# A change to a kernel

A Trainium2 kernel in raw Bass. Each change is traced through the code before it is run; then its result is given, and at the end why.

## The inputs

From the reference program:

~~~python
kernel_name = 'mk_vit_tower_cls_d1_tok_img1024_r4_1d1ebd'
~~~

The reference program's inputs, by name, type and shape:

~~~text
x: float32 [32, 256, 256, 1]
cls_tok: float32 [1, 1, 256]
L0_tok_Wa: float32 [1024, 1]
L0_tok_ba: float32 [1]
L0_tok_Wd1: float32 [3072, 3]
L0_tok_bd1: float32 [3]
L0_tok_Wd2: float32 [12288, 3]
L0_tok_bd2: float32 [3]
L0_tok_Wd3: float32 [49152, 3]
L0_tok_bd3: float32 [3]
L0_attn_w_qkv: float32 [256, 16, 192]
L0_attn_b_qkv: float32 [16, 192]
L0_attn_w_out: float32 [16, 64, 256]
L0_attn_b_out: float32 [256]
L0_ffn_w_gate: float32 [1024, 256]
L0_ffn_w_up: float32 [1024, 256]
L0_ffn_w_down: float32 [256, 1024]
~~~

## The kernel

This version passes the check below. Parts that the changes do not touch are left out, as marked.

~~~python
from contextlib import ExitStack
import concourse.bass as bass
from concourse import mybir
ALU = mybir.AluOpType
ACT = mybir.ActivationFunctionType
AX = mybir.AxisListType
F32 = mybir.dt.float32
F16 = mybir.dt.float16
P = 128
IMAGES, SIDE = 32, 256
HEADS, DH = 16, 64
INNER = 1024
T = SIDE // P
KC = SIDE // P
PAIRS = HEADS // 2
# ... lines 16 to 19 left out
WSCALE = 64.0
# ... lines 21 to 23 left out
TP_RING, PTR_RING = 4, 2
COS_ON_POOL = list(range(8))
QK_GROUPS = 8
GROUPS = [0, 4, 1, 5, 2, 6, 3, 7]
BEFORE_SYN = 5
BANDS, OPS, TERMS, BLOCK = 10, 4, 3, 8
FACTORS = OPS * TERMS
# ... lines 31 to 34 left out
class Chain:
# ... lines 36 to 42 left out
    def settle(self):
        self.eng.wait_ge(self.sem, self.base + self.n)
# ... lines 45 to 51 left out
def vit_layer(nc, x, cls_tok, Wa, ba, Wd1, bd1, Wd2, bd2, Wd3, bd3, w_qkv, b_qkv, w_out, b_out,
              w_gate, w_up, w_down, c_cos, c_sin, c_rel, c_mask, c_row, c_avg, c_eye, out):
    with ExitStack() as ctx:
        def sb(name, shape, dt=F32):
            return ctx.enter_context(nc.sbuf_tensor(name, shape, dt))
        def sem(name):
            return ctx.enter_context(nc.semaphore(name))
        cos = sb("cos", [P, SIDE])
        sin = sb("sin", [P, SIDE])
# ... lines 61 to 64 left out
        ones = sb("ones", [P, P])
# ... lines 66 to 70 left out
        wo_h, wo_l = half_view(5120, 1024, PAIRS), half_view(6144, 1024, PAIRS)
# ... lines 72 to 90 left out
        wsc = sb("wsc", [P, 16])
# ... lines 92 to 112 left out
        rq = sb("rq", [P, 2, 2, SIDE])
        rot = sb("rot", [P, 2, 2, SIDE])
# ... lines 115 to 152 left out
        rawo = carve(PAIRS * SIDE).rearrange("p (j n) -> p j n", j=PAIRS)
# ... lines 154 to 174 left out
        psum = [ctx.enter_context(nc.psum_tensor(f"bank{i}", [P, 512], F32)) for i in range(8)]
# ... lines 176 to 180 left out
        z_ready, ez_ready, spread_gates, bcast_ready, ops_ready = sem("z_ready"), sem("ez_ready"), sem("spread_gates"), sem("bcast_ready"), sem("ops_ready")
        fill_done, cls_var, cls_rstd, cls_normed = sem("fill_done"), sem("cls_var"), sem("cls_rstd"), sem("cls_normed")
        spread_ready, spread_copied, abs_ready, cls_turned = sem("spread_ready"), sem("spread_copied"), sem("abs_ready"), sem("cls_turned")
        xct_ready, mean_ready, cls_kv, vcls_ready, ob_ready = sem("xct_ready"), sem("mean_ready"), sem("cls_kv"), sem("vcls_ready"), sem("ob_ready")
        w_hi, tern_ready, turned, turned_copied = sem("w_hi"), sem("tern_ready"), sem("turned"), sem("turned_copied")
        ff_done, w_split, wo_split, ob_copied = sem("ff_done"), sem("w_split"), sem("wo_split"), sem("ob_copied")
# ... lines 187 to 194 left out
        qk_ready, rq_ready, t1_done, t2_ready, qk_done = sem("qk_ready"), sem("rq_ready"), sem("t1_done"), sem("t2_ready"), sem("qk_done")
        rot_done = [sem("rot_done0"), sem("rot_done1")]
        pcos_done = sem("pcos_done")
# ... lines 198 to 207 left out
        def image(i):
            return 0 <= i < IMAGES
# ... lines 210 to 213 left out
        def rope_out(par, g):
            if g < 4:
                return qt[par][:, 2 * g:2 * g + 2, :].rearrange("p j (t n) -> p j t n", t=T)
            first = kt[par][:, 2 * g - 8:2 * g - 6, 0:P]
            return bass.AP(first.tensor, first.offset, [first.ap[0], first.ap[1], [W0, T], [1, P]])
        def wait_cos(eng, b, g):
# ... lines 220 to 222 left out
            eng.wait_ge(pcos_done if on_pool else t1_done, len(groups) * (b - 1) + done)
        def weight_parts(wqk, wv, k):
            n = HEADS * DH
            for dst, q in ((wqk[:, k, 0:n], 0), (wqk[:, k, n:2 * n], 1)):
                dst = dst.rearrange("p (h i two) -> p two h i", h=HEADS, two=2)
# ... lines 228 to 232 left out
        def _(sp):
# ... lines 234 to 238 left out
            sp.dma_start(clsb, cls_tok[0, 0:1, :].broadcast_to([P, SIDE])).then_inc(const_in, 16)
            for dst, src in ((eye[:, :], c_eye), (rel, c_rel), (mask, c_mask), (avg[:, :, :], c_avg)):
                sp.dma_start(dst, src).then_inc(const_in, 16)
# ... lines 242 to 244 left out
            def load_x(a):
                src = x[a].rearrange("(t p) c o -> p t (c o)", p=P)
                fence(sp)
                sp.dma_start(xin[:, :, :], src).then_inc(x_in, 16)
# ... lines 249 to 253 left out
            for k, b in enumerate((bd1, bd2, bd3)):
                sp.dma_start(gbias[:, 3 * k:3 * k + 3], b.unsqueeze(0).broadcast_to([P, 3])).then_inc(late_in, 16)
            sp.dma_start(gbias[:, 9:10], ba.unsqueeze(0).broadcast_to([P, 1])).then_inc(late_in, 16)
            sp.wait_ge(z_done, 2)
            sp.dma_start(raw[:, 0], w_qkv[0:P]).then_inc(raw_in[0], 16)
            for two in range(2):
                lanes = slice(two * DH, (two + 1) * DH)
                for q in range(2):
                    sp.dma_start(bqk_in[lanes, q * PAIRS:(q + 1) * PAIRS],
# ... lines 263 to 266 left out
            sp.dma_start(rawo, w_out.rearrange("(j a) d m -> (a d) j m", a=2)).then_inc(rawo_in, 16)
            sp.dma_start(bo_row, b_out.unsqueeze(0)).then_inc(late_in, 16)
            for dst, src in ((cos, c_cos), (sin, c_sin)):
                for two in range(2):
                    for turn in range(2):
                        at = two * DH + turn * 32
                        sp.dma_start(dst[two * DH + turn:(two + 1) * DH:2, :], src[at:at + 32, :]).then_inc(late_in, 16)
# ... lines 274 to 278 left out
            def rotate(b, g):
                if not image(b):
                    return
                sp.wait_ge(rq_ready, 8 * b + g + 1)
                fence(sp)
                if g >= 2 or not isinstance(b, int) or b > 0:
                    sp.wait_ge(qk_done, 8 * b + g - 1)
                fence(sp)
                for q in range(2):
                    sp.dma_start(rot[q::2, g % 2], rq[1 - q::2, g % 2]).then_inc(rot_done[g % 2], 16)
            def move(c):
# ... lines 290 to 295 stand in the diff
                fence(sp)
                sp.dma_start(hr2[:, c % 2, :], hr[:, c % 2, :]).then_inc(hr_moved, 16)
            def load(a):
                if not image(a):
# ... lines 300 to 315 left out
            def step(s):
                rotate(s - 1, 3)
                rotate(s - 1, 4)
                load(s + 1)
                rotate(s - 1, 5)
                rotate(s - 1, 6)
                rotate(s - 1, 7)
                store(s - 3, 1)
                rotate(s, 0)
                rotate(s, 1)
                rotate(s, 2)
# ... lines 327 to 333 left out
        def _(pool):
            pool.memset(ones[:, :], 1.0).then_inc(fill_done, 1)
            pool.memset(negh[:, :], -0.5).then_inc(fill_done, 1)
            pool.memset(magic[:, :], MAGIC).then_inc(fill_done, 1)
            pool.memset(round_to[:, :], ROUND).then_inc(fill_done, 1)
            pool.memset(half_zero[:, :], -HALF_ZERO).then_inc(fill_done, 1)
            pool.wait_ge(fill_done, 2)
            pool.wait_ge(cls_var, 1)
            pool.tensor_tensor(rstd[:, 0:1], ve[:, 0:1], negh[:, :], ALU.pow).then_inc(cls_rstd, 1)
            def first_operators():
                pool.wait_ge(x_in, 16)
                pool.tensor_tensor(s1[:, :, :], xin[:, :, 0::2], xin[:, :, 1::2], ALU.add).then_inc(coeffs, 1)
                pool.wait_ge(coeffs, 1)
                pool.tensor_tensor(s2[:, :, :], s1[:, :, 0::2], s1[:, :, 1::2], ALU.add).then_inc(coeffs, 1)
                pool.wait_ge(coeffs, 2)
                pool.tensor_tensor(s3[:, :, :], s2[:, :, 0::2], s2[:, :, 1::2], ALU.add).then_inc(coeffs, 1)
                pool.wait_ge(coeffs, 3)
                pool.wait_ge(const_in, 16 * 5)
                pool.wait_ge(ops_ready, 1)
                pool.tensor_tensor(rowop[:, :, :].rearrange("p o (b r) -> p o b r", r=BLOCK),
                                   ops[:, 0, :, :].unsqueeze(2).broadcast_to([P, OPS, P // BLOCK, BLOCK]),
                                   avg[:, 2, :].rearrange("p (b r) -> p b r", r=BLOCK).unsqueeze(1).broadcast_to([P, OPS, P // BLOCK, BLOCK]), ALU.mult).then_inc(rowop_ready, 1)
            def row_operators(a):
                if not image(a) or a == 0:
                    return
                pool.wait_ge(ops_ready, 2 if a <= 16 else 3)
# ... lines 360 to 363 left out
                pool.tensor_tensor(s1[:, :, :], xin[:, :, 0::2], xin[:, :, 1::2], ALU.add).then_inc(coeffs, 1)
                pool.wait_ge(coeffs, 3 * a + 2)
                pool.tensor_tensor(rowop[:, :, :].rearrange("p o (b r) -> p o b r", r=BLOCK),
                                   op_now[:, :, :].unsqueeze(2).broadcast_to([P, OPS, P // BLOCK, BLOCK]),
                                   avg[:, 2, :].rearrange("p (b r) -> p b r", r=BLOCK).unsqueeze(1).broadcast_to([P, OPS, P // BLOCK, BLOCK]), ALU.mult)
# ... lines 369 to 399 stand in the diff
                    return
                if a >= 2:
                    pool.wait_ge(hr_moved, 16 * (a - 1))
                elif a == 0:
                    pool.wait_ge(ob_copied, 1)
                obb = ob[:, :].unsqueeze(1).broadcast_to([P, T, SIDE])
                pool.wait_ge(h_ready, a + 1)
# ... lines 407 to 412 stand in the diff
                rotate(s + 1, 2)
                row_operators(s + 2)
                token_rstd(s)
                rotate(s + 1, 3)
                rotate(s + 1, 4)
                rotate(s + 1, 5)
                image_rstd(s + 2)
                rotate(s + 1, 6)
                rotate(s + 1, 7)
# ... lines 422 to 425 left out
        def _(act):
            def identity(dst, src, **kw):
                return act.activation(dst, src, ACT.Identity, **kw)
            def exps(c, h):
                if not image(c):
# ... lines 431 to 437 left out
            def weights_hi(c, h):
                if not image(c):
# ... lines 440 to 445 left out
            def attended_hi(c, g):
                if not image(c):
                    return
                u = at_use(c, g)
                if c:
                    act.wait_ge(op_ready, c)
# ... lines 452 to 458 stand in the diff
                    ins = identity(xt_h[:, kc, :], b_bank[:, kc * SIDE:(kc + 1) * SIDE], bias=neg_cls[:, kc:kc + 1])
                ins.then_inc(xth_done, 1)
            def inner_out(e, t):
                if not block(e):
# ... lines 463 to 465 left out
                    act.wait_ge(down_ready, 2 * e + t)
                identity(q2t[:, :, :].rearrange("p j n -> p (j n)"), g_bank[:, :].bitcast(F16), bias=half_zero[:, 0:1]).then_inc(q2t_done, 1)
            def tokens_out(e):
                if not block(e):
# ... lines 470 to 477 stand in the diff
                    wait_cos(act, b, g - 2)
                    act.wait_ge(rot_done[g % 2], 128 * b + 32 * (g // 2))
                if g == 0 and b == 0:
                    act.wait_ge(cls_turned_in, 16 * 4)
                at = 2 * GROUPS[g]
                q_scale = 1.0 / WSCALE / (3 * DH) ** 0.5 if at < PAIRS else 1.0 / WSCALE
                identity(rq[:, g % 2, 0], b_bank[:, 0:SIDE], bias=bqk[:, at:at + 1], scale=q_scale)
                ins = identity(rq[:, g % 2, 1], b_bank[:, SIDE:512], bias=bqk[:, at + 1:at + 2], scale=q_scale)
                ins.then_inc(rq_ready, 1)
            def values_hi(b, v):
                if not image(b):
                    return
# ... lines 490 to 496 stand in the diff
                    act.wait_ge(h_ready, a)
                act.activation(pair_sum[:, :, :].rearrange("p t n -> p (t n)"), u_bank[:, 0:SIDE], ACT.Copy).then_inc(coarse_out_done, 1)
            def round_tokens(e):
                if not block(e):
# ... lines 501 to 519 left out
            for p in range(6):
                act.wait_ge(spread_ready, 2 * p + 1)
                act.activation(lo_of_pair[p], psum[2 * p % 8][:, 0:3 * (128 >> p // 2)], ACT.Copy).then_inc(lo_copied, 1)
            act.wait_ge(z_done, 2)
            for k in range(KC):
                act.wait_ge(raw_in[k], 16)
                for dst, src in weight_parts(wqk_h, wv_h, k):
                    act.activation(dst, src, ACT.Copy, scale=WSCALE).then_inc(w_hi, 1)
# ... lines 528 to 544 stand in the diff
                exps(s, 2)
                to_rotate(s + 1, 1)
                weights_hi(s, 0)
                round_inner(s - 1, 1)
                to_rotate(s + 1, 2)
# ... lines 550 to 557 left out
                to_rotate(s + 1, 3)
# ... lines 559 to 561 left out
                to_rotate(s + 1, 4)
                weights_hi(s, 5)
                coarse_out(s + 2)
# ... lines 565 to 567 left out
                to_rotate(s + 1, 5)
# ... lines 569 to 572 left out
                to_rotate(s + 1, 6)
# ... lines 574 to 576 left out
                to_rotate(s + 1, 7)
# ... lines 578 to 596 left out
                input_hi(s + 2)
# ... lines 598 to 601 left out
                to_rotate(s + 2, 0)
# ... lines 603 to 605 left out
        def _(pe):
            def split3(dst, lhs, rhs, start, stop, parts=((0, 0), (0, 1), (1, 0))):
                for n, (l, r) in enumerate(parts):
                    ins = pe.matmul(dst, lhs[l], rhs[r], start=start and n == 0, stop=stop and n == len(parts) - 1)
# ... lines 610 to 612 left out
            for lvl, (w, n) in enumerate(((rd3, 128), (rd2, 64), (rd1, 32))):
                plus, minus = row[2 * lvl], row[2 * lvl + 1]
                for t in range(T):
# ... lines 616 to 620 left out
                    for lohi in range(2):
                        bank = psum[(2 * pair + lohi) % 8][:, 0:3 * n]
                        if lohi == 0:
                            ins = pe.matmul(bank, minus[0:n, rows], w[0:n, 0, :], start=True, stop=True)
                        else:
                            pe.matmul(bank, plus[0:n, rows], w[0:n, 1, :], start=True, stop=False)
                            ins = pe.matmul(bank, minus[0:n, rows], w[0:n, 2, :], start=False, stop=True)
# ... lines 628 to 630 left out
            for t in range(T):
                pe.matmul(psum[4 + t][:, 0:32], row[4][0:32, t * P:(t + 1) * P], rda[0:32, :], start=True, stop=True).then_inc(spread_ready, 1)
# ... lines 633 to 635 left out
            for k in range(KC):
                ins = pe.transpose(psum[0][:, k * P:(k + 1) * P], xn2[:, 0, k * P:(k + 1) * P], eye[:, :])
            ins.then_inc(cls_turned, 1)
            zbank = psum[7][0:Z_ROWS, 0:IMAGES * Z_COLS]
            for q in range(4):
                pe.wait_ge(xs_in[q], 16)
                for j in range(P // Z_COLS):
# ... lines 643 to 653 stand in the diff
                pe.wait_ge(tern_ready, w + 1)
                for k in range(2):
# ... lines 656 to 662 stand in the diff
                        else:
                            jj, m = 4 * k + j // 2, j % 2
                            src = tern[w][:, m * INNER + jj * P:m * INNER + (jj + 1) * P]
                        ins = pe.transpose(bank[:, j * P:(j + 1) * P], src, eye16[:, :])
                    ins.then_inc(turned, 1)
            def cls_part(bank, parts, pairs):
                for j in pairs:
                    for q in parts:
                        for two in range(2):
                            for k in range(KC):
                                ins = pe.matmul(bank[two * DH:(two + 1) * DH, q * PAIRS + j:q * PAIRS + j + 1], raw[:, k, 2 * j + two, q * DH:(q + 1) * DH], xct[:, k, 0:1],
                                                start=k == 0, stop=k == KC - 1)
                ins.then_inc(cls_kv, 1)
# ... lines 676 to 684 stand in the diff
            cls_part(psum[4], (0, 1), range(0, 4))
# ... lines 686 to 692 stand in the diff
                    return
                par = c % 2
                if j % 2 == 0:
                    pe.wait_ge(qk_done, 8 * c + j + 2)
# ... lines 697 to 699 left out
                for half, bank in zip(halves, s_bank):
                    pe.matmul(bank[:, 0:W0], qt[par][half, j, 0:P], kt[par][half, j, 0:W0], start=True, stop=True)
                for half, bank in zip(halves, s_bank):
                    pe.matmul(bank[:, W0:SCOLS], qt[par][half, j, P:SIDE], kt[par][half, j, :], start=True, stop=True).then_inc(s_ready, 1)
            def transposes(c, h):
                if not image(c):
# ... lines 706 to 714 left out
            def out_transposes(c, g):
                if not image(c):
# ... lines 717 to 724 left out
            def values(c, h):
                if not image(c):
# ... lines 727 to 734 left out
                for t in range(T):
                    dst = o_bank[:, t * SIDE + (h % 4) * DH:t * SIDE + (h % 4 + 1) * DH]
                    blocks = [(0, 0)] if t == 0 else [(1, 0), (2, 1)]
                    for n, (pb, kb) in enumerate(blocks):
                        ins = split3(dst, (ptr_h[:, h % PTR_RING, pb, :], ptr_l[:, h % PTR_RING, pb, :]),
                                     (vh[par][:, kb, feat], vl[par][:, kb, feat]), n == 0, n == len(blocks) - 1)
                ins.then_inc(pv_done, 1)
            def turn_input(a):
                if not image(a) or begun and a == 0:
# ... lines 744 to 751 left out
            def synthesise(a):
                if not image(a) or begun and a == 0:
                    return
                if a:
                    pe.wait_ge(rq_ready, 8 * (a - 1) + BEFORE_SYN)
                pe.wait_ge(rowop_ready, a + 1)
                pe.matmul(b_bank[:, :], rowop[:, 0, :], xin[:, :, :].rearrange("p t n -> p (t n)"), start=True, stop=True).then_inc(syn_ready, 1)
            def coarse(a):
                if not image(a) or begun and a == 0:
# ... lines 761 to 764 left out
                for o, (src, n) in enumerate(((s1, 128), (s2, 64), (s3, 32))):
                    rhs = src[:, :, :].rearrange("p t n -> p (t n)")
                    if o > 0:
                        rhs = rhs.unsqueeze(2).broadcast_to([P, T * n, 128 // n])
# ... lines 769 to 775 stand in the diff
                if g == 0:
                    pe.wait_ge(xtl_done, b + 1)
                elif g == BEFORE_SYN and image(b + 1):
                    pe.wait_ge(h_ready, b + 2)
                else:
                    pe.wait_ge(rq_ready, 8 * b + g)
                for i in range(2):
                    chunk = slice((2 * GROUPS[g] + i) * P, (2 * GROUPS[g] + i + 1) * P)
                    for kc in range(KC):
                        ins = split3(b_bank[:, i * SIDE:(i + 1) * SIDE], (wqk_h[:, kc, chunk], wqk_l[:, kc, chunk]),
                                     (xt_h[:, kc, :], xt_l[:, kc, :]), kc == 0, kc == KC - 1)
                ins.then_inc(qk_ready, 1)
            def project_v(b, v):
                if not image(b):
# ... lines 790 to 792 left out
                if v == 0:
                    pe.wait_ge(rq_ready, 8 * b + 8)
# ... lines 795 to 801 left out
            def turn_tokens(e):
# ... lines 803 to 806 left out
                if image(e + 2):
                    pe.wait_ge(coarse_out_done, e + 3)
                pe.wait_ge(xq_ready, e + 1)
                for kc in range(KC):
                    for t in range(T):
                        at = kc * SIDE + t * P
                        ins = pe.transpose(u_bank[:, :].bitcast(F16)[:, at:at + P], xq[:, t, kc * P:(kc + 1) * P], eye16[:, :])
                ins.then_inc(xqt_ready, 1)
            def attention_out(e, p):
                if not image(e - 1):
                    return
                t, j0, j1 = OP_PARTS[p]
                if (e, p) == (1, 0):
                    pe.wait_ge(wo_split, 1)
# ... lines 821 to 825 left out
                for j in range(j0, j1):
                    ins = split3(g_bank[:, t * SIDE:(t + 1) * SIDE], (at_h[:, t, j, :], at_l[:, t, j, :]),
                                 (wo_h[:, j, :], wo_l[:, j, :]), j == 0, j == PAIRS - 1)
                if p == 2:
                    ins.then_inc(op_ready, 1)
            def gate_up(e, n):
# ... lines 832 to 834 left out
                if (e, n) == (0, 0):
                    pe.wait_ge(turned_copied, 6)
                pe.wait_ge(xqt_done, e + 1)
                for bank, read, ready, base in ((g_bank, gate_done, g_ready, 0), (u_bank, gu_done, up_ready, INNER)):
                    if n >= 1:
                        pe.wait_ge(read, 4 * e + n)
                    if n == 3 and bank is g_bank:
                        pe.wait_ge(q2t_done, 2 * e + 1)
                    for kc in range(KC):
                        ins = pe.matmul(bank[:, :], xqt[:, kc, t * P:(t + 1) * P],
# ... lines 845 to 855 left out
            def turn_inner(e, t):
                if not block(e):
                    return
                pe.wait_ge(gate_done, 4 * e + 3 + t)
                pe.wait_ge(round_done, 2 * e + t + 1)
                for j in range(INNER // P):
                    ins = pe.transpose(g_bank[:, :].bitcast(F16)[:, j * P:(j + 1) * P], q2[t][:, j * P:(j + 1) * P], eye16[:, :])
# ... lines 863 to 878 stand in the diff
                down(s - 2, 1)
                out_transposes(s - 2, 3)
                values(s - 1, 0)
                values(s - 1, 1)
# ... lines 883 to 886 left out
                project(s, 3)
# ... lines 888 to 891 left out
                project(s, 4)
# ... lines 893 to 900 left out
                project(s, 5)
# ... lines 902 to 904 left out
                project(s, 6)
# ... lines 906 to 908 left out
                project(s, 7)
# ... lines 910 to 951 left out
        def _(dve):
            ts, tt, stt = dve.tensor_scalar, dve.tensor_tensor, dve.scalar_tensor_tensor
            prep_chain = Chain(dve, prep, 0)
# ... lines 955 to 985 left out
            def spread_factors():
                tt(spread_out.rearrange("p (b f) -> p b f", f=FACTORS), gs[rows, 26:26 + FACTORS].unsqueeze(1).broadcast_to([IMAGES, IMAGES, FACTORS]),
                   eye[rows, rows].unsqueeze(2).broadcast_to([IMAGES, IMAGES, FACTORS]), ALU.mult).then_inc(spread_gates, 1)
# ... lines 989 to 1010 left out
            def image_operators(i, n):
                part = terms[:, 0:n * FACTORS * BLOCK]
                link(tt(part.rearrange("p (b k r) -> p b k r", k=FACTORS, r=BLOCK),
                        fac[:, i * FACTORS:(i + n) * FACTORS].rearrange("p (b k) -> p b k", k=FACTORS).unsqueeze(3).broadcast_to([P, n, FACTORS, BLOCK]),
                        pats[:, :, :].unsqueeze(1).broadcast_to([P, n, FACTORS, BLOCK]), ALU.mult))
                dve.tensor_reduce(ops[:, i:i + n, :, :].rearrange("p b o r -> p (b o) r"), part.rearrange("p (b k r) -> p b r k", k=TERMS, r=BLOCK), AX.X, ALU.add).then_inc(ops_ready, 1)
            def ternary(k, part):
                w = (rawg, rawu, rawd)[k]
                if part == 0:
                    link(ts(w, w, wsc[:, 6 + k:7 + k], 1.0, ALU.mult, ALU.min))
                elif part == 1:
                    link(ts(w, w, -1.0, MAGIC, ALU.max, ALU.add))
                else:
                    ts(tern[k], w, -MAGIC, None, ALU.add).then_inc(tern_ready, 1)
            def weights_split(k, parts):
                both = list(zip(weight_parts(wqk_l, wv_l, k), weight_parts(wqk_h, wv_h, k)))
                for i in parts:
                    (dst, src), (hi, _) = both[i]
                    dve.wait_ge(w_hi, 5 * k + i + 1)
                    mark(stt(dst, src, WSCALE, hi, ALU.mult, ALU.subtract))
# ... lines 1031 to 1033 left out
            ts(ve[:, 0:1], mv[:, 0, 1:2], 1e-5, None, ALU.add).then_inc(cls_var, 1)
            mark(dve.tensor_copy(eye16[:, :], eye[:, :]))
            for p in range(6):
# ... lines 1037 to 1041 left out
                dst = gmap[:, t, :, band].rearrange("p (c two r) o -> p c two r o", two=2, r=rep)
                lo = lo_of_pair[p].rearrange("p (c o) -> p c o", o=3).unsqueeze(2).broadcast_to([P, n, rep, 3])
                hi = psum[(2 * p + 1) % 8][:, 0:3 * n].rearrange("p (c o) -> p c o", o=3).unsqueeze(2).broadcast_to([P, n, rep, 3])
                tt(dst[:, :, 0], lo, hi, ALU.add)
                tt(dst[:, :, 1], lo, hi, ALU.subtract).then_inc(gmap_ready, 1)
                if p == 1:
                    dve.wait_ge(cls_rstd, 1)
                    ts(xn2[:, 0, :], clsb, mv[:, 0, 0:1], rstd[:, 0:1], ALU.subtract, ALU.mult).then_inc(cls_normed, 1)
            for t in range(T):
                dve.wait_ge(spread_ready, 13 + t)
                dve.tensor_copy(gmap[:, t, :, 9].rearrange("p (c r) -> p c r", r=8),
                                psum[4 + t][:, 0:32].unsqueeze(2).broadcast_to([P, 32, 8])).then_inc(gmap_ready, 1)
            for h in range(HEADS):
                slope = 2.0 ** (-0.5 * (h + 1)) * 8.0
                mark(stt(bias[:, h, :], rel, slope, mask, ALU.mult, ALU.add))
            dve.wait_ge(cls_turned, 1)
            for k in range(KC):
                mark(ts(neg_cls[:, k:k + 1], psum[0][:, k * P:k * P + 1], -1.0, None, ALU.mult))
            dve.tensor_copy(rot[:, 0, 0, :], psum[0][:, 0:KC * P]).then_inc(xct_ready, 1)
            square = eye[0:Z_ROWS, 0:Z_ROWS]
            mark(dve.tensor_reduce(diag[0:Z_ROWS, :], square.rearrange("p (c o) -> p c o", o=BANDS), AX.X, ALU.add))
            link(dve.tensor_reduce(pick[0:Z_ROWS, :], square.rearrange("p (c o) -> p o c", o=BANDS), AX.X, ALU.add))
            row_patterns()
            dve.wait_ge(ff_in, 16 * 3)
            for k, w in enumerate((rawg, rawu, rawd)):
                dve.tensor_reduce(wsc[:, k:k + 1], w, AX.X, ALU.add, apply_absolute_value=True).then_inc(abs_ready, 1)
            dve.wait_ge(cls_turned, 2)
            mean = wsc[:, 3:6]
            ts(mean, psum[1][:, 0:3], 1.0 / (INNER * SIDE), 1e-5, ALU.mult, ALU.max).then_inc(mean_ready, 1)
            dve.wait_ge(mean_ready, 1)
            link(dve.reciprocal(wsc[:, 6:9], mean))
# ... lines 1073 to 1093 stand in the diff
            for k in range(KC):
                weights_split(k, range(4))
            dve.wait_ge(cls_kv, 2)
            dve.wait_ge(bias_in, 16 * 6)
            mark(tt(bqk_in[:, 0:PAIRS], psum[4][:, 0:PAIRS], bqk_in[:, 0:PAIRS], ALU.add))
            tt(bqk_in[:, PAIRS:2 * PAIRS], psum[4][:, PAIRS:2 * PAIRS], bqk_in[:, PAIRS:2 * PAIRS], ALU.add).then_inc(cls_added, 1)
            prep_chain.settle()
            ts(bqk_in[:, 0:PAIRS], bqk_in[:, 0:PAIRS], (3 * DH) ** -0.5, None, ALU.mult).then_inc(cls_added, 1)
            ca, ce = Chain(dve, chain_a, CHAIN_A), Chain(dve, chain_e, CHAIN_E)
            begun = False
            def evict_scores(c, h):
                if not image(c):
# ... lines 1106 to 1111 left out
                r, bank = tp[:, h % TP_RING], s_bank[h % 2]
                for t in range(T):
                    cols = slice(0, W0) if t == 0 else slice(W0, SCOLS)
                    b = bias[:, h, W0:2 * W0] if t == 0 else bias[:, h, 0:KW]
                    dve.tensor_tensor_reduce(r[:, cols], bank[:, cols], b, -1.0, 3.0e38, ALU.add, ALU.min,
                                             nm[:, t, h:h + 1]).then_inc(t_done, 1)
            def weights_lo(c, h):
                if not image(c):
# ... lines 1120 to 1122 left out
                tt(ptr_l[:, h % PTR_RING], pt_bank[u % 2][:, 0:3 * P].rearrange("p (b n) -> p b n", b=3), ptr_h[:, h % PTR_RING], ALU.subtract).then_inc(pt_free, 1)
            def attended_lo(c, g):
                if not image(c):
# ... lines 1126 to 1129 left out
                tt(at_l[:, :, feat, :], pt_bank[u % 2][:, :].rearrange("p (t j n) -> p t j n", t=T, j=2), at_h[:, :, feat, :], ALU.subtract).then_inc(pt_free, 1)
            def reciprocals(c, g):
                if not image(c):
# ... lines 1133 to 1137 left out
            def normalise(c, g):
                if not image(c):
                    return
                dve.wait_ge(rinv_ready, 4 * c + g + 1)
                dve.wait_ge(pv_done, 16 * c + 4 * g + 4)
                n = 4 * c + g - 2
                if n >= 0:
# ... lines 1145 to 1150 stand in the diff
                chain.settle()
                fence(dve)
                for t in range(T):
                    chain.mark(dve.bn_aggr(agg[:, t, :], stats[:, t, :]))
                chain.settle()
                ts(shifted[:, :], agg[:, :, 1], 1e-5, None, ALU.add).then_inc(ready, 1)
            def centre_tokens(ep):
                for t in range(T):
                    ce.mark(ts(xn2[:, t, :], h2[:, ep, t, :], mv2[:, t, 0:1], 0.0, ALU.subtract, ALU.max, accum_out=es[:, 8 + t:9 + t]))
                ce.settle()
                ce.link(dve.tensor_reduce(es[:, 0:2], xn2[:, :, :], AX.X, ALU.max, apply_absolute_value=True))
            def token_scales(e):
# ... lines 1163 to 1167 left out
                ce.settle()
# ... lines 1169 to 1171 left out
                for t in range(T):
                    ts(es[:, 6 + t:7 + t], es[:, t:t + 1], wsc[:, 9:10], None, ALU.mult).then_inc(hscale_ready, 1)
                for t in range(T):
                    ce.mark(ts(es[:, 10 + t:11 + t], es[:, t:t + 1], es[:, t:t + 1], wsc[:, 12:13], ALU.mult, ALU.mult))
                ce.settle()
            def output(e, t):
# ... lines 1178 to 1182 left out
                stt(h2[:, ep, t, :], (u_bank, g_bank)[t][:, 0:SIDE], es[:, 20 + t:21 + t], h2[:, ep, t, :], ALU.mult, ALU.add).then_inc(out_ready, 1)
            def inner_scale(e, t):
# ... lines 1185 to 1188 left out
                ts(es[:, 20 + t:21 + t], peak, wsc[:, 11:12], None, ALU.mult).then_inc(oscale_ready, 1)
            def residual(e):
# ... lines 1191 to 1196 left out
                dst = h2[:, ep]
                if e == 0:
                    for t in range(T):
                        ins = tt(dst[:, t, :], clsb, ob[:, :], ALU.add)
                    ins.then_inc(h2_done, 1)
                    dve.wait_ge(h2_done, 1)
                else:
                    dve.wait_ge(op_ready, e)
                    dve.wait_ge(hr_moved, 16 * e)
                    stt(dst, g_bank[:, :].rearrange("p (t n) -> p t n", t=T), 1.0 / WSCALE,
                        hr2[:, 1 - ep, :].rearrange("p (t n) -> p t n", t=T), ALU.mult, ALU.add).then_inc(h2_done, 1)
                    dve.wait_ge(h2_done, e + 1)
                norm_stats(ce, dst, st2, mv2, ve2, var2_ready, e)
                centre_tokens(ep)
            def input_lo(a):
                if not image(a) or begun and a == 0:
                    return
                dve.wait_ge(xth_done, a + 1)
                for kc in range(KC):
                    ins = stt(xt_l[:, kc, :], b_bank[:, kc * SIDE:(kc + 1) * SIDE], neg_cls[:, kc:kc + 1], xt_h[:, kc, :], ALU.add, ALU.subtract)
                ins.then_inc(xtl_done, 1)
            def values_lo(b, v):
                if not image(b):
                    return
                cols = slice(v % 2 * 512, (v % 2 + 1) * 512)
# ... lines 1222 to 1228 stand in the diff
                if a:
                    dve.wait_ge(hr_ready, a)
# ... lines 1231 to 1237 stand in the diff
                norm_stats(ca, hh, st, mv, ve, var_ready, a)
            def normalise_image(a):
                if not image(a) or begun and a == 0:
                    return
                dve.wait_ge(rstd_ready, a + 1)
                for t in range(T):
                    ins = ts(xn[:, t, :], hh[:, t, :], mv[:, t, 0:1], rstd[:, t:t + 1], ALU.subtract, ALU.mult)
                ins.then_inc(xn_ready, 1)
            def gate(e, n):
# ... lines 1247 to 1250 left out
                stt(th[:, n % 2], th[:, n % 2], 1.0, g_bank[:, :], ALU.add, ALU.mult).then_inc(gate_done, 1)
            def gate_up(e, n):
# ... lines 1253 to 1258 left out
                tt(gu[t][:, cols], u_bank[:, :], th[:, n % 2], ALU.mult).then_inc(gu_done, 1)
# ... lines 1260 to 1267 left out
                else:
                    inner_scale(e, t)
            image_out(0)
            image_stats(0)
# ... lines 1272 to 1295 stand in the diff
            begun = True
            def step(s):
                image_out(s - 1)
                evict_scores(s - 3, 8)
                evict_scores(s - 3, 9)
                weights_lo(s - 3, 6)
                image_stats(s - 1)
# ... lines 1303 to 1370 left out
def shape_tables():
# ... lines 1372 to 1374 left out
    cos = np.tile(np.cos(angle), (4, 1))
    sin = np.tile(np.concatenate([-np.sin(angle), np.sin(angle)]), (2, 1))
# ... lines 1377 to 1408 left out
~~~

## The check

Each version is built for the chip and then run in the instruction-level simulator with its race detector on. The run must end, and the outputs must be finite and agree with the reference within bounds. A version can fail by a data race, a semaphore race, a deadlock, NaN or inf, wrong values, a read of memory that it has not written, or a refusal by the build. The simulator fills memory that was never written with NaN and refuses most reads of bytes that still belong to an earlier tile.

## Change 1, to the kernel above

~~~diff
--- before.py
+++ after.py
@@ -290,6 +290,8 @@
                 if not image(c):
                     return
                 sp.wait_ge(hr_ready, c + 1)
+                if c == 0:
+                    sp.wait_ge(turned, 6)
                 fence(sp)
                 if c >= 2:
                     sp.wait_ge(h2_done, c)
@@ -369,31 +371,38 @@
                 pool.tensor_tensor(s2[:, :, :], s1[:, :, 0::2], s1[:, :, 1::2], ALU.add).then_inc(coeffs, 1)
                 pool.wait_ge(coeffs, 3 * a + 3)
                 pool.tensor_tensor(s3[:, :, :], s2[:, :, 0::2], s2[:, :, 1::2], ALU.add).then_inc(rowop_ready, 1)
+            begun = False
             def token_rstd(e):
                 if not block(e):
                     return
                 pool.wait_ge(var2_ready, e + 1)
                 pool.tensor_tensor(rstd2[:, :], ve2[:, :], negh[:, :].broadcast_to([P, T]), ALU.pow).then_inc(rstd2_ready, 1)
             def image_rstd(a):
-                if not image(a):
+                if not image(a) or begun and a == 0:
                     return
                 pool.wait_ge(var_ready, a + 1)
                 pool.tensor_tensor(rstd[:, :], ve[:, :], negh[:, :].broadcast_to([P, T]), ALU.pow).then_inc(rstd_ready, 1)
             def rotate(b, g):
-                if not image(b):
+                if not image(b) or begun and (b, g) == (0, 0) or b == 0 and g % 2:
                     return
                 par = b % 2
                 pool.wait_ge(rq_ready, 8 * b + g + 1)
+                if b == 0 and g:
+                    pool.wait_ge(pcos_done, g)
                 if g == 0 and b > 1:
                     pool.wait_ge(t_done, 32 * (b - 1))
                 dst = rope_out(par, GROUPS[g])
                 pool.tensor_tensor(dst, rq[:, g % 2].rearrange("p j (t n) -> p j t n", t=T),
                                    cos[:, :].rearrange("p (t n) -> p t n", t=T).unsqueeze(1).broadcast_to([P, 2, T, P]), ALU.mult).then_inc(pcos_done, 1)
                 pool.wait_ge(rot_done[g % 2], 128 * b + 32 * (g // 2 + 1))
+                if b == 0 and g:
+                    pool.wait_ge(t2_ready, g)
                 r = rot[:, g % 2]
                 pool.tensor_tensor(r, r, sin[:, :].unsqueeze(1).broadcast_to([P, 2, SIDE]), ALU.mult).then_inc(t2_ready, 1)
                 wait_cos(pool, b, g)
                 pool.wait_ge(t2_ready, 8 * b + g + 1)
+                if b == 0 and g:
+                    pool.wait_ge(qk_done, g)
                 pool.tensor_tensor(dst, dst, r.rearrange("p j (t n) -> p j t n", t=T), ALU.add).then_inc(qk_done, 1)
             def add_bias(a):
                 if not image(a):
@@ -407,6 +416,9 @@
                 pool.tensor_tensor(hr[:, a % 2, :].rearrange("p (t n) -> p t n", t=T), hh[:, :, :], obb, ALU.add).then_inc(hr_ready, 1)
             first_operators()
             pool.wait_ge(late_in, 16 * 13)
+            image_rstd(0)
+            rotate(0, 0)
+            begun = True
             def step(s):
                 rotate(s + 1, 0)
                 rotate(s + 1, 1)
@@ -452,7 +464,7 @@
                 act.wait_ge(pt_ready, u + 1)
                 act.activation(at_h[:, :, 2 * g:2 * g + 2, :], pt_bank[u % 2][:, :].rearrange("p (t j n) -> p t j n", t=T, j=2), ACT.Copy).then_inc(hi_done, 1)
             def input_hi(a):
-                if not image(a):
+                if not image(a) or begun and a == 0:
                     return
                 act.wait_ge(xt_ready, a + 1)
                 for kc in range(KC):
@@ -470,8 +482,9 @@
                     return
                 act.wait_ge(xqt_ready, e + 1)
                 identity(xqt[:, :, :].rearrange("p k n -> p (k n)"), u_bank[:, 0:SIDE].bitcast(F16), bias=half_zero[:, 0:1]).then_inc(xqt_done, 1)
+            begun = False
             def to_rotate(b, g):
-                if not image(b):
+                if not image(b) or begun and b == 0 and g < 3:
                     return
                 act.wait_ge(qk_ready, 8 * b + g + 1)
                 if g >= 2 or b:
@@ -490,7 +503,7 @@
                 act.wait_ge(v_ready, 4 * b + v + 1)
                 act.activation(vh[b % 2][:, v // 2, (v % 2) * 512:(v % 2 + 1) * 512], b_bank[:, :], ACT.Copy, scale=1.0 / WSCALE).then_inc(vh_done, 1)
             def coarse_out(a):
-                if not image(a):
+                if not image(a) or begun and a == 0:
                     return
                 act.wait_ge(coarse_ready, a + 1)
                 if a:
@@ -528,17 +541,29 @@
                 if k == 0:
                     act.wait_ge(z_ready, 1)
                     act.activation(ez[0:IMAGES, :], zz[0:IMAGES, :], ACT.Exp).then_inc(ez_ready, 1)
-            for u in range(6):
+            def weights_out(u):
                 act.wait_ge(turned, u + 1)
-                src = psum[u % 4][:, :].bitcast(F16)
+                src = psum[(0, 1, 4, 6)[u % 4]][:, :].bitcast(F16)
                 if u < 4:
                     ins = act.activation(wgu[:, u % 2, (u // 2) * INNER:(u // 2 + 1) * INNER], src, ACT.Copy)
                 else:
                     ins = act.activation(wdn[:, 4 * (u - 4):4 * (u - 4) + 4, :].rearrange("p j n -> p (j n)"), src, ACT.Copy)
                 ins.then_inc(turned_copied, 1)
+            coarse_out(0)
+            weights_out(0)
+            weights_out(1)
+            input_hi(0)
+            to_rotate(0, 0)
+            to_rotate(0, 1)
+            weights_out(2)
+            weights_out(3)
+            to_rotate(0, 2)
+            weights_out(4)
+            weights_out(5)
             act.wait_ge(rawo_in, 16)
             act.wait_ge(tern_ready, 3)
             act.activation(wo_h[:, :, :], rawo, ACT.Copy, scale=WSCALE).then_inc(w_hi, 1)
+            begun = True
             def step(s):
                 weights_hi(s - 1, 15)
                 exps(s, 1)
@@ -643,11 +668,11 @@
                     at = (q % 2) * P + j * Z_COLS
                     ins = pe.matmul(zbank, gmap[:, q // 2, at:at + Z_COLS, :].rearrange("p c o -> p (c o)"), xs[q][:, :, j * Z_COLS:(j + 1) * Z_COLS],
                                     start=(q, j) == (0, 0), stop=(q, j) == (3, P // Z_COLS - 1))
+                    if (q, j) == (3, 24):
+                        pe.wait_ge(fill_done, 5)
+                        pe.wait_ge(abs_ready, 3)
+                        pe.matmul(psum[1][:, 0:3], ones[:, :], wsc[:, 0:3], start=True, stop=True).then_inc(cls_turned, 1)
                 ins.then_inc(z_done, 1)
-                if q == 2:
-                    pe.wait_ge(fill_done, 5)
-                    pe.wait_ge(abs_ready, 3)
-                    pe.matmul(psum[1][:, 0:3], ones[:, :], wsc[:, 0:3], start=True, stop=True).then_inc(cls_turned, 1)
             pe.wait_ge(zm_ready, 1)
             pe.matmul(psum[6][0:IMAGES, 0:BANDS], zm[0:Z_ROWS, :], pick[0:Z_ROWS, :], start=True, stop=True).then_inc(zsum_ready, 1)
             def turn_weights(w):
@@ -656,7 +681,7 @@
                     u = 2 * w + k
                     if u >= 4:
                         pe.wait_ge(turned_copied, u - 3)
-                    bank = psum[u % 4][:, :].bitcast(F16)
+                    bank = psum[(0, 1, 4, 6)[u % 4]][:, :].bitcast(F16)
                     for j in range(8):
                         if w < 2:
                             src = tern[w][:, j * SIDE + k * P:j * SIDE + (k + 1) * P]
@@ -676,9 +701,6 @@
             def out_bias(pairs):
                 for j in pairs:
                     pe.matmul(psum[2][:, 0:SIDE], vcls[:, j:j + 1].broadcast_to([P, P]), rawo[:, j, :], start=j == 0, stop=False)
-            pe.wait_ge(mean_ready, 1)
-            turn_weights(0)
-            turn_weights(1)
             pe.wait_ge(xct_ready, 1)
             for k in range(KC):
                 pe.wait_ge(raw_in[k], 16)
@@ -686,7 +708,6 @@
             pe.wait_ge(spread_gates, 1)
             pe.matmul(psum[6][:, 0:IMAGES * FACTORS], ones[0:IMAGES, :], spread_out, start=True, stop=True).then_inc(bcast_ready, 1)
             cls_part(psum[4], (0, 1), range(4, PAIRS))
-            turn_weights(2)
             begun = False
             def scores(c, j):
                 if not image(c):
@@ -769,7 +790,7 @@
                     ins = pe.matmul(u_bank[:, 0:SIDE], rowop[:, o + 1, :], rhs, start=o == 0, stop=o == 2)
                 ins.then_inc(coarse_ready, 1)
             def project(b, g):
-                if not image(b) or begun and (b, g) == (0, 0):
+                if not image(b) or begun and b == 0 and g < 3:
                     return
                 if g == 0 and b == 0:
                     pe.wait_ge(w_split, 1)
@@ -863,16 +884,20 @@
                 ins.then_inc(q2t_ready, 1)
             synthesise(0)
             coarse(0)
-            pe.wait_ge(turned_copied, 4)
             cls_part(psum[3], (2,), range(PAIRS))
+            pe.wait_ge(mean_ready, 1)
+            turn_weights(0)
             turn_input(0)
             pe.wait_ge(rawo_in, 16)
             pe.wait_ge(late_in, 16 * 13)
             pe.wait_ge(vcls_ready, 1)
-            out_bias(range(0, 4))
             project(0, 0)
-            out_bias(range(4, PAIRS))
+            out_bias(range(PAIRS))
             pe.matmul(psum[2][:, 0:SIDE], ones[0:1, :], bo_row, start=False, stop=True).then_inc(ob_ready, 1)
+            project(0, 1)
+            turn_weights(1)
+            project(0, 2)
+            turn_weights(2)
             begun = True
             def step(s):
                 scores(s - 1, 3)
@@ -1073,21 +1098,20 @@
             mark(ts(wsc[:, 9:10], wsc[:, 3:4], 0.5 / 127.0, None, ALU.mult))
             link(ts(wsc[:, 10:12], wsc[:, 4:6], 1.0 / 127.0, None, ALU.mult))
             mark(tt(wsc[:, 12:13], wsc[:, 9:10], wsc[:, 10:11], ALU.mult))
-            for k in range(2):
-                for part in range(3):
-                    ternary(k, part)
+            ternary(0, 0)
+            ternary(0, 1)
             dve.wait_ge(z_done, 4)
             zt4 = zt[0:Z_ROWS, :].rearrange("p (b c) -> p b c", c=Z_COLS)
             link(tt(zt4, psum[7][0:Z_ROWS, 0:IMAGES * Z_COLS].rearrange("p (b c) -> p b c", c=Z_COLS),
                     diag[0:Z_ROWS, :].unsqueeze(1).broadcast_to([Z_ROWS, IMAGES, Z_COLS]), ALU.mult))
             dve.tensor_reduce(zm[0:Z_ROWS, :], zt4, AX.X, ALU.add).then_inc(zm_ready, 1)
-            ternary(2, 0)
+            ternary(0, 2)
             dve.wait_ge(late_in, 16 * 13)
             softmax_inputs()
-            ternary(2, 1)
+            ternary(1, 0)
             image_factors()
             spread_factors()
-            ternary(2, 2)
+            ternary(1, 1)
             dve.wait_ge(bcast_ready, 1)
             link(dve.tensor_copy(fac[:, :], psum[6][:, 0:IMAGES * FACTORS]))
             image_operators(0, 1)
@@ -1145,6 +1169,20 @@
                     dve.wait_ge(pt_ready, at_use(n // 4, n % 4) + 1)
                 tt(ao[:, g % 2].rearrange("p t (h d) -> p t h d", h=4), o_bank[:, :].rearrange("p (t h d) -> p t h d", t=T, h=4),
                    rinv[:, g % 2].unsqueeze(3).broadcast_to([P, T, 4, DH]), ALU.mult).then_inc(ao_ready, 1)
+            def rotate(b, g):
+                r = rot[:, g % 2].rearrange("p j (t n) -> p j t n", t=T)
+                dst = rope_out(b % 2, GROUPS[g])
+                dve.wait_ge(rq_ready, g + 1)
+                dve.wait_ge(pcos_done, g)
+                tt(dst, rq[:, g % 2].rearrange("p j (t n) -> p j t n", t=T),
+                   cos[:, :].rearrange("p (t n) -> p t n", t=T).unsqueeze(1).broadcast_to([P, 2, T, P]), ALU.mult).then_inc(pcos_done, 1)
+                dve.wait_ge(rot_done[g % 2], 32 * (g // 2 + 1))
+                dve.wait_ge(t2_ready, g)
+                tt(rot[:, g % 2], rot[:, g % 2], sin[:, :].unsqueeze(1).broadcast_to([P, 2, SIDE]), ALU.mult).then_inc(t2_ready, 1)
+                dve.wait_ge(pcos_done, g + 1)
+                dve.wait_ge(t2_ready, g + 1)
+                dve.wait_ge(qk_done, g)
+                tt(dst, dst, r, ALU.add).then_inc(qk_done, 1)
             def norm_stats(chain, src, stats, agg, shifted, ready, index):
                 for t in range(T):
                     chain.mark(dve.bn_stats(stats[:, t, :], src[:, t, :]))
@@ -1222,7 +1260,7 @@
                 dve.wait_ge(vh_done, 4 * b + v + 1)
                 stt(vl[b % 2][:, v // 2, cols], b_bank[:, :], 1.0 / WSCALE, vh[b % 2][:, v // 2, cols], ALU.mult, ALU.subtract).then_inc(vl_done, 1)
             def image_out(a):
-                if not image(a) or begun and a == 0:
+                if not image(a) or begun and a < 2:
                     return
                 dve.wait_ge(syn_ready, a + 1)
                 dve.wait_ge(coarse_out_done, a + 1)
@@ -1231,7 +1269,7 @@
                 tt(hh[:, :, :].rearrange("p t (n r) -> p t n r", r=2), b_bank[:, :].rearrange("p (t n r) -> p t n r", t=T, r=2),
                    pair_sum[:, :, :].unsqueeze(3).broadcast_to([P, T, 128, 2]), ALU.add).then_inc(h_ready, 1)
             def image_stats(a):
-                if not image(a) or begun and a == 0:
+                if not image(a) or begun and a < 2:
                     return
                 ca.begin(a)
                 dve.wait_ge(h_ready, a + 1)
@@ -1272,24 +1310,33 @@
             dve.wait_ge(cls_kv, 3)
             tt(vcls, psum[3][:, 2 * PAIRS:3 * PAIRS], bv[:, :], ALU.add).then_inc(vcls_ready, 1)
             normalise_image(0)
-            dve.wait_ge(ops_ready, 1)
-            image_operators(1, 16)
+            ternary(1, 2)
             input_lo(0)
             prep_chain.settle()
             dve.tensor_copy(gs[:, 40:41], magic[:, :]).then_inc(w_split, 1)
             for k in range(KC):
                 weights_split(k, (4,))
-            dve.wait_ge(w_hi, 11)
-            stt(wo_l[:, :, :], rawo, WSCALE, wo_h[:, :, :], ALU.mult, ALU.subtract).then_inc(wo_split, 1)
             prep_chain.settle()
             dve.wait_ge(w_split, 1)
             dve.tensor_copy(gs[:, 40:41], magic[:, :]).then_inc(w_split, 1)
             dve.wait_ge(cls_turned_in, 16 * 4)
             for p in range(2):
                 mark(dve.tensor_copy(kt[p][:, :, CLS:CLS + 1].rearrange("p j o -> p (j o)"), kcls))
+            for part in range(3):
+                ternary(2, part)
+            prep_chain.settle()
+            rotate(0, 1)
             dve.wait_ge(ob_ready, 1)
-            prep_chain.settle()
             dve.tensor_copy(ob[:, :], psum[2][:, 0:SIDE]).then_inc(ob_copied, 1)
+            dve.wait_ge(ops_ready, 1)
+            image_operators(1, 16)
+            rotate(0, 3)
+            image_out(1)
+            image_stats(1)
+            rotate(0, 5)
+            dve.wait_ge(w_hi, 11)
+            stt(wo_l[:, :, :], rawo, WSCALE, wo_h[:, :, :], ALU.mult, ALU.subtract).then_inc(wo_split, 1)
+            rotate(0, 7)
             dve.wait_ge(ops_ready, 2)
             image_operators(17, 15)
             dve.wait_ge(ob_copied, 1)
~~~

### Trace

1. The hunks, in order:
   - SP `move(0)` gains a wait on `turned` 6.
   - Pool takes only the even groups of image 0, and `image_rstd(0)` and `rotate(0, 0)` move to its prologue. The touched semaphores are `pcos_done`, `t2_ready` and `qk_done`.
   - ACT runs `coarse_out(0)`, `input_hi(0)`, `to_rotate(0, 0..2)` and six `weights_out` calls in a prologue, with banks (0, 1, 4, 6).
   - PE moves the mean matmul (`psum[1]`) to z step (3, 24). It spreads `turn_weights` between `project(0, 0..2)` and drops `wait_ge(turned_copied, 4)`.
   - DVE spreads `ternary`, gains `rotate(0, 1/3/5/7)`, takes `image_out(1)` and `image_stats(1)` early, and moves `image_operators(1, 16)` and `wo_l`.

2. Does the mean matmul run at all? It needs j = 24 in `range(P // Z_COLS)`, so 25 or more steps, which means Z_COLS of 5 or less. `Z_ROWS` is within 128 partitions and splits into columns by ten bands, so 8 would also fit the array. The defining line is left out. At Z_COLS = 4 there are 32 steps and the matmul is reached once. A printed contradiction is absent, so this stays a residual risk. `ins` still names the z matmul, so `z_done` counts to 4. DVE reaches the `abs_ready` reductions before its own wait on `z_done` 4, so that pair has no cycle. The accumulation in bank 7 is undisturbed: the Trainium skill (PSUM) states that `first_mm` clears only the output's own bank, and this output is bank 1.

3. PE and ACT prologues side by side.
   - PE: synthesise, coarse, cls_part 3, turn 0, turn_input, p0, out_bias, p1, turn 1, p2, turn 2.
   - ACT: coarse_out, out 0, out 1, input_hi, rot 0, rot 1, out 2, out 3, rot 2, out 4, out 5.
   - p1 waits `rq_ready` 1 (rot 0); p2 waits `rq_ready` 2 (rot 1); both precede out 2 on ACT or need nothing from it. u = 4 waits `turned_copied` 1 and u = 5 waits 2, already met by out 0 and out 1. The two orders agree.
   - `tern_ready` 1, 2 and 3 come from `ternary(0, 2)`, `ternary(1, 2)` and `ternary(2, 2)`. The last sits before DVE's `rotate(0, 1)`, so turn 2 does not depend on any DVE rotation.

4. Banks of the transposes. Bank 1 held the mean; `wait_ge(mean_ready, 1)` still precedes turn 0. Bank 4 held the class keys and queries: DVE's reads lead to `cls_added`, and ACT's rot 0 waits `cls_turned_in` 64, which the hidden SP lines fill; p1 waits rot 0 before turn 1. Bank 6 held the broadcast factors: `fac` is copied before `image_operators(0, 1)`, whose `ops_ready` 1 gates `rowop_ready` 1 and so `synthesise(0)`. Bank 3 no longer carries transposes, which is what the dropped wait guarded. The names of the step banks are left out; `gate_up(0, 0)` keeps `wait_ge(turned_copied, 6)`, and `project(0, 4)` waits `rq_ready` 4, which ACT raises after out 5, before image 0's scores that follow.

5. Shared counters: can two engines' increments meet one wait? For image 0, Pool g = 0 raises `pcos_done` to 1; DVE g = 1 waits 1 and raises 2; Pool g = 2 waits 2; DVE g = 7 waits 7 and raises 8. `t2_ready` carries the same `wait_ge(t2_ready, g)`, and `qk_done` the same `wait_ge(qk_done, g)`, on both engines. Each increment is therefore ordered after the previous one.

6. The handover to image 1 has no such wait: Pool `rotate(1, 0)` checks only `rq_ready` 9 before incrementing `pcos_done`. Could it land before DVE's eighth? `rq_ready` 9 needs `project(1, 0)`, which waits `xtl_done` 2. That is `input_lo(1)` on DVE, after its prologue's `rotate(0, 7)`. The Trainium skill (PSUM) calls the VectorE queue strict FIFO, and `rotate(0, 7)` itself waits `pcos_done` 8 and `t2_ready` 8 before its last `tt`. Its `qk_done` 8 precedes the later DVE increment. The handover is closed.

7. DVE rotation data. g = 1 waits `rq_ready` 2, then `rot_done[1]` 32 (two DMAs of 16); g = 7 waits 128. SP reuses a slot of `rot` after `qk_done` g − 1, so `rotate(0, 3)` waits for DVE's add of g = 1. ACT overwrites `rq` after `pcos_done` and `rot_done` of g − 2. `cos` and `sin` arrive under `late_in` 208, which is 4 + 1 + 8 DMAs; DVE waits for it before `softmax_inputs()`. `rot[:, 0, 0]` also received the class columns; the last cls_part precedes p0 in PE order, hence `rq_ready` 1 and SP's write. All operands are SBUF starting at partition 0, with equal shapes.

8. Is there a cycle through `image_out(1)`? It waits `syn_ready` 2, `coarse_out_done` 2 and `hr_ready` 1. `synthesise(1)` waits `rq_ready` 5, needing groups 0 to 4: Pool 0, 2 and DVE 1 free the slots, and those need nothing later. `rowop_ready` 2 needs `ops_ready` 2, produced before DVE's `rotate(0, 3)`. `hr_ready` 1 is Pool's `add_bias(0)`, whose call is left out. The old schedule needed `h_ready` 2 before `project(0, 5)`, and Pool's `rotate(0, 5)` needs that too, so the call already came early. It waits `ob_copied`, which follows only `rotate(0, 1)`, whose Pool partner `rotate(0, 0)` now sits in the prologue.

9. SP `move(0)` now waits for `hr_ready` 1, which indirectly needs SP's `rotate(0, 1)`. The visible body of the SP step has no move before `rotate(s, 2)`, so in step 0 the move follows the rotations. `turned` 6 needs only PE's prologue. No cycle is seen there.

10. DVE chains and reuse. `prep_chain.settle()` precedes `rotate(0, 1)` and covers the `kt` class columns and the ternary links. `image_out(1)` overwrites `hh` after `hr_ready` 1; `image_stats(1)` overwrites `ve` after `rstd_ready` 1 was waited. `wo_l` waits `w_hi` 11 = 10 + 1. `begun and a < 2` removes the duplicates. The ternary buffers live longer than before; their carving is left out, and the new `turned` wait covers `hr2`.

11. No printed line yields a fault. The riskiest new access is the two-engine increment of `pcos_done` and `qk_done`, closed by `wait_ge(pcos_done, g)`, `wait_ge(qk_done, g)` and, at the handover, `xtl_done` 2. Residual risk lies in the hidden z step count and in hidden overlaps of the carved buffers. The forecast is a pass.

Verdict before the run: it passes the check (chance of passing: 72 in 100).

### Result

The version passed the check. It also gave the right result on a Trainium2 chip.

## Why change 1 passed

A near version deadlocked:

~~~text
DeadlockException: Deadlock detected!
simulate(): machine quiescent with 41 timeline(s) still parked — deadlock:
  core 0 I-11653: parked on SemWait { wait: SyncWait { sync_type: semaphore, id: 154, ant_name: Some("h_ready"), wait_mode: sem_ge_imm, wait_value: Some(2), wait_reg: None }, receive_overhead_ns: 29 }
  core 0 I-11671:
~~~

From that version to this one:

~~~diff
--- before.py
+++ after.py
@@ -1261,5 +1261,5 @@
                 stt(vl[b % 2][:, v // 2, cols], b_bank[:, :], 1.0 / WSCALE, vh[b % 2][:, v // 2, cols], ALU.mult, ALU.subtract).then_inc(vl_done, 1)
             def image_out(a):
-                if not image(a) or begun and a == 0:
+                if not image(a) or begun and a < 2:
                     return
                 dve.wait_ge(syn_ready, a + 1)
@@ -1270,5 +1270,5 @@
                    pair_sum[:, :, :].unsqueeze(3).broadcast_to([P, T, 128, 2]), ALU.add).then_inc(h_ready, 1)
             def image_stats(a):
-                if not image(a) or begun and a == 0:
+                if not image(a) or begun and a < 2:
                     return
                 ca.begin(a)
@@ -1332,4 +1332,6 @@
             image_operators(1, 16)
             rotate(0, 3)
+            image_out(1)
+            image_stats(1)
             rotate(0, 5)
             dve.wait_ge(w_hi, 11)
~~~

The likeliest place to break was a circle between DVE and PE over `h_ready`.

In `project`, `elif g == BEFORE_SYN and image(b + 1): pe.wait_ge(h_ready, b + 2)` makes `project(0, 5)` wait for `h_ready` 2. Only `image_out(1)` on DVE raises that count from 1 to 2. DVE's new `rotate(0, 5)` starts with `dve.wait_ge(rq_ready, g + 1)`, that is 6, and ACT raises it only after `project(0, 5)`. So `image_out(1)` must stand ahead of `rotate(0, 5)` in DVE's order. The rule comes from the code; the Trainium skill (PSUM page) adds that VectorE's queue is strict FIFO.

This version puts `image_out(1)` and `image_stats(1)` between `rotate(0, 3)` and `rotate(0, 5)`, and `begun and a < 2` stops the step from running them again. `image_out(1)` itself waits for `syn_ready` 2, which takes `rq_ready` 5 through `synthesise(1)`, for `coarse_out_done` 2 and for `hr_ready` 1; the pass shows that none of these needs DVE's `rotate(0, 5)`.

The near version left `image_out(1)` to the steps. Its message shows a wait on `h_ready` 2 parked, and the simulator stopped quiescent. The message names no engine; the waiter is likely PE's `project(0, 5)`.

In the kernel before the change Pool did `rotate(0, 5)`, so DVE reached `image_out(1)` without waiting for `rq_ready` 6. The chip run was also right.

The trace in hindsight. Step 8 decided it: it tests a cycle through `image_out(1)` and cites "needed `h_ready` 2 before `project(0, 5)`". It never says that DVE's own `rotate(0, 5)` needs `rq_ready` 6 and would close the circle if placed first, and step 11 ranks the shared counters above it.

False: step 9, "`turned` 6 needs only PE's prologue". It also needs `tern_ready` 3 from DVE, and `turned_copied` 2 and `rq_ready` 2 from ACT.

Steps 2, 4, 8, 9 and 10 rest partly on left-out lines: Z_COLS, the step banks and `cls_turned_in`, the `add_bias(0)` call, the rest of the SP step, and the carving behind "covers `hr2`". For this run the pass settles that (3, 24) is reached and that no hidden overlap showed.

To carry over. When work is moved onto another engine's in-order queue, list the counts that each moved wait needs, follow each back through the other engines, and check that every increment on the way that the same engine issues stands earlier in its queue.
